# A change to a kernel

A Trainium2 kernel in Tile for eight cores. Each change is traced through the code before it is run; then its result is given, and at the end why.

## The inputs

From the reference program:

~~~python
kernel_name = 'mk_vit_tower_cls_d1_tok_img256_3e24b0'
~~~

The reference program's inputs, by name, type and shape, before any split over the cores:

~~~text
x: bfloat16 [32, 256, 64, 64]
cls_tok: bfloat16 [1, 1, 256]
L0_tok_ln_q_w: bfloat16 [256]
L0_tok_ln_q_b: bfloat16 [256]
L0_tok_Wq: bfloat16 [256, 256]
L0_tok_ln_kv_w: bfloat16 [256]
L0_tok_ln_kv_b: bfloat16 [256]
L0_tok_Wkv: bfloat16 [512, 256]
L0_tok_proj_w: bfloat16 [256, 256]
L0_tok_proj_b: bfloat16 [256]
L0_attn_W_ih: bfloat16 [256, 256]
L0_attn_W_hh: bfloat16 [256, 256]
L0_attn_b_ih: bfloat16 [256]
L0_attn_b_hh: bfloat16 [256]
L0_ffn_router_w: bfloat16 [8, 256]
L0_ffn_w1: bfloat16 [8, 256, 256]
L0_ffn_b1: bfloat16 [8, 256]
L0_ffn_w2: bfloat16 [8, 256, 256]
L0_ffn_b2: bfloat16 [8, 256]
~~~

## The kernel

This version passes the check below.

~~~python
import numpy as np
import concourse.bass as bass
import concourse.tile as tile
from concourse import mybir
AF = mybir.ActivationFunctionType
OP = mybir.AluOpType
AX = mybir.AxisListType
F32 = mybir.dt.float32
BF = mybir.dt.bfloat16
NG = 8
BIG = 1.0e30
def input_shard_spec():
    return {"x": (None, None, ("core_a", "core_b", "hbm"), None)}
def _consts():
    ident = np.eye(128, dtype=np.float32)
    pool = np.zeros((128, 8), np.float32)
    tok = np.arange(128)
    pool[tok, 2 * (tok // 32) + (tok % 8) // 4] = 1.0 / 16
    row = np.arange(128)
    p2 = (row // 8) % 2
    mask_l = np.zeros((128, 128), np.float32)
    mask_l[0, :] = np.where(p2 == 0, -BIG, 0)
    mask_l[1, :] = np.where(p2 == 1, -BIG, 0)
    px2 = (tok % 8) // 4
    mask_r = np.zeros((128, 128), np.float32)
    mask_r[0, :] = px2 != 0
    mask_r[1, :] = px2 != 1
    hm = np.zeros((128, 4), np.float32)
    hm[row, row // 32] = 1.0
    ones2 = np.zeros((128, 128), np.float32)
    ones2[0:2, :] = 1.0
    return np.concatenate([ident, pool, mask_l, mask_r, hm, ones2], axis=1).astype(np.float32)
def kernel(tc, ins, outs):
    nc = tc.nc
    out = outs[0]
    V, S, G, PE = nc.vector, nc.scalar, nc.gpsimd, nc.tensor
    x = ins["x"]
    carr = _consts()
    NCST = carr.shape[1]
    cdram = nc.inline_tensor(carr)
    from contextlib import ExitStack
    with ExitStack() as es:
        const = es.enter_context(tc.sbuf_pool(name="const", bufs=1))
        wrk = es.enter_context(tc.sbuf_pool(name="wrk", bufs=2))
        sml = es.enter_context(tc.sbuf_pool(name="sml", bufs=3))
        ps = es.enter_context(tc.psum_pool(name="ps", bufs=1))
        def mm_ps(shape, dt=F32, tag="mm", bufs=3):
            return ps.tile(shape, dt, name="p_" + tag, tag=tag, bufs=bufs)
        cst = const.tile([128, NCST], BF, name="cst")
        G.dma_start(cst[:], cdram[:, :])
        o = 0
        ident = cst[:, 0:128]
        poolm = cst[:, 128:136]
        mask_l = cst[:, 136:264]
        mask_r = cst[:, 264:392]
        hmask = cst[:, 392:396]
        ones2 = cst[:, 396:524]
        xg = []
        for g in range(NG):
            t = wrk.tile([128, 2, 4, 512], BF, name="x", bufs=3)
            xg.append(t)
        def load_x(g):
            for ch in range(2):
                src = x[4 * g:4 * g + 4, ch * 128:(ch + 1) * 128, :, :].rearrange("i c r w -> c i (r w)")
                nc.sync.dma_start(xg[g][:, ch, :, :], src)
        load_x(0)
        def bload(name, n=128, eng=None):
            t = const.tile([n, 256], BF, name="b_" + name)
            (eng or S).dma_start(t[:], ins[name].partition_broadcast(n) if False else ins[name][:].unsqueeze(0).broadcast_to([n, 256]))
            return t
        wq_n = const.tile([128, 2, 256], BF, name="wq_n")
        S.dma_start(wq_n[:], ins["L0_tok_Wq"][:, :].rearrange("(a p) c -> p a c", p=128))
        wkv_n = const.tile([128, 4, 256], BF, name="wkv_n")
        S.dma_start(wkv_n[:], ins["L0_tok_Wkv"][:, :].rearrange("(a p) c -> p a c", p=128))
        lqw = bload("L0_tok_ln_q_w")
        lqb = bload("L0_tok_ln_q_b")
        lkw = bload("L0_tok_ln_kv_w")
        lkb = bload("L0_tok_ln_kv_b")
        pjb = bload("L0_tok_proj_b")
        pj_n = const.tile([128, 2, 256], BF, name="pj_n")
        S.dma_start(pj_n[:], ins["L0_tok_proj_w"][:, :].rearrange("(a p) c -> p a c", p=128))
        wih_n = const.tile([128, 2, 256], BF, name="wih_n")
        S.dma_start(wih_n[:], ins["L0_attn_W_ih"][:, :].rearrange("(a p) c -> p a c", p=128))
        whh_n = const.tile([128, 2, 256], BF, name="whh_n")
        S.dma_start(whh_n[:], ins["L0_attn_W_hh"][:, :].rearrange("(a p) c -> p a c", p=128))
        brow = const.tile([128, 256], BF, name="brow")
        V.memset(brow[:], 0.0)
        S.dma_start(brow[0:1, :], ins["L0_attn_b_ih"][:].unsqueeze(0))
        S.dma_start(brow[1:2, :], ins["L0_attn_b_hh"][:].unsqueeze(0))
        rw_n = const.tile([8, 256], BF, name="rw_n")
        S.dma_start(rw_n[:], ins["L0_ffn_router_w"][:, :])
        clsb = const.tile([32, 256], BF, name="clsb")
        S.dma_start(clsb[:], ins["cls_tok"][:, :, :].rearrange("a b c -> (a b) c").broadcast_to([32, 256]))
        for g in range(1, NG):
            load_x(g)
        b2p = const.tile([128, 256], BF, name="b2p")
        V.memset(b2p[:], 0.0)
        S.dma_start(b2p[0:8, :], ins["L0_ffn_b2"][:, :])
        b1_n = const.tile([8, 256], BF, name="b1_n")
        S.dma_start(b1_n[:], ins["L0_ffn_b1"][:, :])
        w1 = const.tile([128, 8, 2, 256], BF, name="w1")
        w2 = const.tile([128, 8, 2, 256], BF, name="w2")
        nc.sync.dma_start(w1[:].rearrange("p e a f -> p (e a) f"), ins["L0_ffn_w1"][:, :, :].rearrange("e (a p) f -> p (e a) f", p=128))
        nc.sync.dma_start(w2[:].rearrange("p e a f -> p (e a) f"), ins["L0_ffn_w2"][:, :, :].rearrange("e (a p) f -> p (e a) f", p=128))
        neghalf = const.tile([128, 16], F32, name="neghalf")
        V.memset(neghalf[:], -0.5)
        onescol = const.tile([128, 1], BF, name="onescol")
        V.memset(onescol[:], 1.0 / 256)
        def fold(dst, src, w_b, scale):
            t = wrk.tile([128, 256], F32, name="fold_t")
            V.tensor_tensor(t[:], src, w_b[:], OP.mult)
            s = sml.tile([128, 1], F32, name="fold_s")
            V.tensor_reduce(s[:], t[:], AX.X, OP.add)
            V.tensor_scalar(s[:], s[:], -1.0 / 256, None, OP.mult)
            V.tensor_scalar(dst, t[:], s[:], scale, OP.add, OP.mult)
        def bias_col(dst, src, b_b, scale):
            t = wrk.tile([128, 256], F32, name="fold_t")
            V.tensor_tensor(t[:], src, b_b[:], OP.mult)
            V.tensor_reduce(dst, t[:], AX.X, OP.add)
            if scale != 1.0:
                V.tensor_scalar(dst, dst, scale, None, OP.mult)
        def wtrans(name, src):
            dst = const.tile([128, 2, 256], BF, name=name)
            p = mm_ps([128, 2, 256], BF)
            for a in range(2):
                for ch in range(2):
                    PE.transpose(p[:, ch, a * 128:(a + 1) * 128], src[:, a, ch * 128:(ch + 1) * 128], ident)
            V.tensor_copy(dst[:], p[:])
            return dst
        wq_f = const.tile([128, 2, 256], BF, name="wq_f")
        wk_f = const.tile([128, 2, 256], BF, name="wk_f")
        wv_f = const.tile([128, 2, 256], BF, name="wv_f")
        qb = const.tile([128, 2], F32, name="qb")
        vb = const.tile([128, 2], F32, name="vb")
        for a in range(2):
            fold(wq_f[:, a, :], wq_n[:, a, :], lqw, 1.0 / 16)
            fold(wk_f[:, a, :], wkv_n[:, a, :], lkw, 1.0)
            fold(wv_f[:, a, :], wkv_n[:, 2 + a, :], lkw, 1.0)
            bias_col(qb[:, a:a + 1], wq_n[:, a, :], lqb, 1.0 / 16)
            bias_col(vb[:, a:a + 1], wkv_n[:, 2 + a, :], lkb, 1.0)
        wqT = wtrans("wqT", wq_f)
        wvT = wtrans("wvT", wv_f)
        pjT = wtrans("pjT", pj_n)
        wihT = wtrans("wihT", wih_n)
        whhT = wtrans("whhT", whh_n)
        rwT = const.tile([128, 2, 8], BF, name="rwT")
        b1T = const.tile([128, 2, 8], F32, name="b1T")
        p = mm_ps([128, 4, 8], BF)
        for ch in range(2):
            PE.transpose(p[:, ch, :], rw_n[:, ch * 128:(ch + 1) * 128], ident[0:8, 0:8])
            PE.transpose(p[:, 2 + ch, :], b1_n[:, ch * 128:(ch + 1) * 128], ident[0:8, 0:8])
        V.tensor_copy(rwT[:], p[:, 0:2, :])
        V.tensor_copy(b1T[:], p[:, 2:4, :])
        atx = []
        for i in range(2):
            t = const.tile([128, 16, 64], BF, name=f"atx{i}")
            G.memset(t[:], 0.0)
            atx.append(t)
        cwp = []
        for i in range(2):
            t = const.tile([128, 128], BF, name=f"cwp{i}")
            G.memset(t[:], 0.0)
            cwp.append(t)
        def ln_stats(src, n):
            st = sml.tile([128, 6], F32, name="bnst")
            V.bn_stats(st[:n, :], src)
            mv = sml.tile([128, 2], F32, name="bnmv")
            V.bn_aggr(mv[:n, :], st[:n, :])
            ve = sml.tile([128, 1], F32, name="bnve")
            V.tensor_scalar(ve[:n, :], mv[:n, 1:2], 1e-5, None, OP.add)
            rs = sml.tile([128, 1], F32, name="bnrs")
            G.tensor_tensor(rs[:n, :], ve[:n, :], neghalf[:n, 0:1], OP.pow)
            return mv, rs
        def ln_apply(dst, src, n):
            mv, rs = ln_stats(src, n)
            V.tensor_scalar(dst, src, mv[:n, 0:1], rs[:n, :], OP.subtract, OP.mult)
        def transpose_rows(dst, src, n):
            p = mm_ps([128, 2, 128], BF)
            for ch in range(2):
                PE.transpose(p[:, ch, 0:n], src[:n, ch * 128:(ch + 1) * 128], ident[0:n, 0:n])
            S.copy(dst, p[:, :, 0:n])
        def rnn_pre(xnT, n):
            rp = ps.tile([128, 2, 128], F32, name="p_rnn", tag="rnn", bufs=1)
            first = True
            for oh in range(2):
                PE.matmul(rp[:, oh, 0:n], brow[:, oh * 128:(oh + 1) * 128], ones2[:, 0:n], start=first, stop=False, skip_group_check=True)
                first = False
                for ch in range(2):
                    PE.matmul(rp[:, oh, 0:n], wihT[:, ch, oh * 128:(oh + 1) * 128], xnT[:, ch, 0:n], start=False, stop=False, skip_group_check=True)
            return rp
        def rnn_steps(rp, hT, h_prev, nsteps, w):
            for t in range(nsteps):
                sl = slice(t * w, (t + 1) * w)
                if h_prev is not None:
                    for oh in range(2):
                        for kh in range(2):
                            PE.matmul(rp[:, oh, sl], whhT[:, kh, oh * 128:(oh + 1) * 128], h_prev[:, kh, :], start=False, stop=True, skip_group_check=True)
                S.activation(hT[:, :, sl], rp[:, :, sl], AF.Tanh)
                h_prev = hT[:, :, sl]
            return h_prev
        last_exp = [None]
        def post_rnn(h0, hT, n, ynT_dst, cwt, acc0):
            hp = mm_ps([128, 256], BF)
            for kh in range(2):
                PE.transpose(hp[:n, kh * 128:(kh + 1) * 128], hT[:, kh, 0:n], ident)
            h1 = wrk.tile([128, 256], F32, name="h1")
            V.tensor_tensor(h1[:n, :], hp[:n, :], h0, OP.add)
            yn = wrk.tile([128, 256], BF, name="yn")
            ln_apply(yn[:n, :], h1[:n, :], n)
            G.tensor_tensor(acc0[:n, :], h1[:n, :], yn[:n, :], OP.add)
            transpose_rows(ynT_dst, yn, n)
            lp = mm_ps([128, 8])
            for ch in range(2):
                PE.matmul(lp[:n, :], ynT_dst[:, ch, :], rwT[:, ch, :], start=ch == 0, stop=ch == 1)
            lg = sml.tile([128, 8], F32, name="lg")
            V.tensor_copy(lg[:n, :], lp[:n, :])
            m8 = sml.tile([128, 8], F32, name="m8")
            V.max(m8[:n, :], lg[:n, :])
            d = sml.tile([128, 8], F32, name="lgd")
            V.tensor_scalar(d[:n, :], lg[:n, :], m8[:n, 0:1], None, OP.subtract)
            e = sml.tile([128, 8], F32, name="lge")
            z = sml.tile([128, 1], F32, name="lgz")
            last_exp[0] = S.activation(e[:n, :], d[:n, :], AF.Exp, accum_out=z[:n, :])
            em = sml.tile([128, 8], F32, name="lgem")
            V.scalar_tensor_tensor(em[:n, :], lg[:n, :], m8[:n, 1:2], e[:n, :], OP.is_ge, OP.mult)
            s2 = sml.tile([128, 1], F32, name="lgs2")
            V.tensor_reduce(s2[:n, :], em[:n, :], AX.X, OP.add)
            V.scalar_tensor_tensor(s2[:n, :], z[:n, :], 1e-12, s2[:n, :], OP.mult, OP.max)
            V.reciprocal(s2[:n, :], s2[:n, :])
            V.tensor_scalar(cwt[:n, :], em[:n, :], s2[:n, :], None, OP.mult)
        cls_xn = const.tile([32, 256], BF, name="cls_xn")
        ln_apply(cls_xn[:], clsb[:], 32)
        cls_xnT = const.tile([128, 2, 32], BF, name="cls_xnT")
        transpose_rows(cls_xnT[:], cls_xn, 32)
        rpc = rnn_pre(cls_xnT[:], 32)
        cls_hT = const.tile([128, 2, 32], BF, name="cls_hT")
        rnn_steps(rpc, cls_hT, None, 32, 1)
        ynT = [const.tile([128, 2, 256], BF, name=f"ynT{c}") for c in range(4)]
        cwts = [const.tile([128, 8], F32, name=f"cw{g}") for g in range(NG + 1)]
        accs = [const.tile([128, 256], F32, name=f"acc{g}") for g in range(NG + 1)]
        ynT_cls = const.tile([128, 2, 32], BF, name="ynT_cls")
        post_rnn(clsb[:], cls_hT, 32, ynT_cls[:], cwts[NG], accs[NG])
        h_prev = None
        for g in range(NG):
            X = xg[g]
            def xtile(buf, t, ch):
                return buf[:, ch * 16 + t, :]
            xr = wrk.tile([128, 32, 128], BF, name="xr")
            xin = X[:].rearrange("c a i (p r) -> c (a i p) r", p=2).rearrange("c n (s w) -> c n s w", s=4)
            xou = xr[:].rearrange("c (n b) (k s e) -> c n (b k) s e", b=2, k=4, s=4)
            for n in range(16):
                V.tensor_copy(xou[:, n], xin[:, n].rearrange("c s (q e) -> c q s e", e=8))
            x2 = wrk.tile([128, 32, 128], BF, name="x2")
            for ch in range(2):
                sl = slice(ch * 16, ch * 16 + 16)
                G.tensor_tensor(x2[:, sl, :], xr[:, sl, :], xr[:, sl, :], OP.mult)
            X = xr
            xt = wrk.tile([128, 16, 256], BF, name="xt")
            stp = mm_ps([128, 16, 2])
            rfp = mm_ps([128, 2, 128])
            for q4 in range(4):
                xp = mm_ps([128, 4, 256], BF, tag="xt", bufs=2)
                for tt in range(4):
                    t = q4 * 4 + tt
                    for ch in range(2):
                        PE.transpose(xp[:, tt, ch * 128:(ch + 1) * 128], xtile(X, t, ch), ident)
                V.tensor_copy(xt[:, q4 * 4:(q4 + 1) * 4, :], xp[:])
            for t in range(16):
                for ch in range(2):
                    PE.matmul(rfp[:, ch, t * 8:(t + 1) * 8], xt[:, t, ch * 128:(ch + 1) * 128], poolm, start=(t == 0 and ch == 0), stop=True, skip_group_check=True)
            for t in range(16):
                for ch in range(2):
                    PE.matmul(stp[:, t, 0:1], xtile(X, t, ch), onescol[:], start=(t == 0 and ch == 0), stop=ch == 1, skip_group_check=True)
                for ch in range(2):
                    PE.matmul(stp[:, t, 1:2], xtile(x2, t, ch), onescol[:], start=False, stop=ch == 1, skip_group_check=True)
            sts = sml.tile([128, 16, 2], F32, name="sts")
            V.tensor_copy(sts[:], stp[:])
            msq = sml.tile([128, 16], F32, name="msq")
            V.tensor_tensor(msq[:], sts[:, :, 0], sts[:, :, 0], OP.mult)
            V.scalar_tensor_tensor(msq[:], sts[:, :, 1], 1e-5, msq[:], OP.add, OP.subtract)
            rstd = sml.tile([128, 16], F32, name="rstd")
            G.tensor_tensor(rstd[:], msq[:], neghalf[:], OP.pow)
            rf = wrk.tile([128, 2, 128], BF, name="rf")
            S.copy(rf[:], rfp[:])
            rtp = mm_ps([128, 256], BF)
            for ch in range(2):
                PE.transpose(rtp[:, ch * 128:(ch + 1) * 128], rf[:, ch, :], ident)
            rfb = wrk.tile([128, 256], F32, name="rfb")
            V.tensor_tensor(rfb[:], rtp[:], pjb[:], OP.add)
            _, rq = ln_stats(rtp[:], 128)
            qp = mm_ps([128, 256])
            for ch in range(2):
                PE.matmul(qp[:], rf[:, ch, :], wqT[:, ch, :], start=ch == 0, stop=ch == 1)
            qs = wrk.tile([128, 256], BF, name="qs")
            S.activation(qs[:], qp[:], AF.Copy, scale=rq[:])
            qtp = mm_ps([128, 2, 128], BF)
            for a in range(2):
                PE.transpose(qtp[:, a, :], qs[:, a * 128:(a + 1) * 128], ident)
            T = wrk.tile([128, 2, 128, 8], BF, name="T")
            for a in range(2):
                qblk = wrk.tile([128, 128, 4], BF, name="qblk")
                V.scalar_tensor_tensor(qblk[:], qtp[:, a, :].unsqueeze(2).broadcast_to([128, 128, 4]), qb[:, a:a + 1],
                                       hmask.unsqueeze(1).broadcast_to([128, 128, 4]), OP.add, OP.mult)
                for ch in range(2):
                    tp = mm_ps([128, 128, 4])
                    PE.matmul(tp[:], wk_f[:, a, ch * 128:(ch + 1) * 128], qblk[:], start=True, stop=True)
                    S.copy(T[:, ch, :, a * 4:(a + 1) * 4], tp[:])
            sp = ps.tile([128, 16, 64], F32, name="p_st", tag="st", bufs=1)
            for t in range(16):
                for ch in range(2):
                    PE.matmul(sp[:, t, :], xtile(X, t, ch), T[:, ch, t * 8:(t + 1) * 8, :].rearrange("c p h -> c (p h)"), start=(t % 8 == 0 and ch == 0), stop=ch == 1, skip_group_check=True)
            sc = wrk.tile([128, 16, 16], BF, name="sc")
            for k in range(4):
                r = slice(32 * k, 32 * k + 32)
                V.tensor_tensor(sc[r, :, :], sp[r, :, 16 * k:16 * k + 16], rstd[r, :].unsqueeze(2).broadcast_to([32, 16, 16]), OP.mult)
            sq = mm_ps([128, 2, 128])
            for pk in range(2):
                PE.matmul(sq[:, pk, :], sc[:, pk * 8:(pk + 1) * 8, :].rearrange("p t f -> p (t f)"), ident, start=pk == 0, stop=False, skip_group_check=True)
                PE.matmul(sq[:, pk, :], mask_l, mask_r, start=False, stop=True, skip_group_check=True)
            sqv = sq[:].rearrange("p k (q f) -> p (k q) f", f=32)
            mx = sml.tile([128, 8], F32, name="mx")
            V.tensor_reduce(mx[:], sqv, AX.X, OP.max)
            dd = wrk.tile([128, 8, 32], F32, name="dd")
            V.tensor_tensor(dd[:], sqv, mx[:].unsqueeze(2).broadcast_to([128, 8, 32]), OP.subtract)
            ee = wrk.tile([128, 8, 32], BF, name="ee")
            S.activation(ee[:], dd[:], AF.Exp)
            sm = sml.tile([128, 8], F32, name="sm")
            V.tensor_reduce(sm[:], ee[:], AX.X, OP.add)
            V.reciprocal(sm[:], sm[:])
            aa = wrk.tile([128, 8, 32], BF, name="aa")
            V.tensor_tensor(aa[:], ee[:], sm[:].unsqueeze(2).broadcast_to([128, 8, 32]), OP.mult)
            atp = mm_ps([128, 16, 16], BF)
            for pk in range(2):
                PE.transpose(atp[:, pk * 8:(pk + 1) * 8, :].rearrange("p t f -> p (t f)"), aa[:, pk * 4:(pk + 1) * 4, :].rearrange("p q f -> p (q f)"), ident)
            AT = atx[g % 2]
            for k in range(4):
                r = slice(32 * k, 32 * k + 32)
                V.tensor_tensor(AT[r, :, 16 * k:16 * k + 16], atp[r, :, :], rstd[r, :].unsqueeze(2).broadcast_to([32, 16, 16]), OP.mult)
            z = wrk.tile([128, 2, 8, 128], BF, name="z")
            for ch in range(2):
                for hf in range(2):
                    zp = mm_ps([128, 8, 64])
                    for t8 in range(8):
                        t = hf * 8 + t8
                        PE.matmul(zp[:, t8, :], xt[:, t, ch * 128:(ch + 1) * 128], AT[:, t, :], start=t8 == 0, stop=True, skip_group_check=True)
                    S.copy(z[:, ch, :, hf * 64:(hf + 1) * 64].rearrange("c h p -> c p h"), zp[:].rearrange("c t (p h) -> c (t p) h", h=8))
            op = mm_ps([128, 256])
            for ch in range(2):
                for h in range(8):
                    PE.matmul(op[:, h * 32:(h + 1) * 32], z[:, ch, h, :], wvT[:, ch, h * 32:(h + 1) * 32], start=(ch == 0 and h == 0), stop=ch == 1, skip_group_check=True)
            os_ = wrk.tile([128, 256], BF, name="os")
            S.copy(os_[:], op[:])
            otp = mm_ps([128, 2, 128], BF)
            for a in range(2):
                PE.transpose(otp[:, a, :], os_[:, a * 128:(a + 1) * 128], ident)
            oT = wrk.tile([128, 2, 128], BF, name="oT")
            for a in range(2):
                S.activation(oT[:, a, :], otp[:, a, :], AF.Identity, bias=vb[:, a:a + 1])
            pp = mm_ps([128, 256])
            for a in range(2):
                PE.matmul(pp[:], oT[:, a, :], pjT[:, a, :], start=a == 0, stop=a == 1)
            h0 = wrk.tile([128, 256], F32, name="h0")
            V.tensor_tensor(h0[:], pp[:], rfb[:], OP.add)
            xn = wrk.tile([128, 256], BF, name="xn")
            ln_apply(xn[:], h0[:], 128)
            xnT = wrk.tile([128, 2, 128], BF, name="xnT")
            transpose_rows(xnT[:], xn, 128)
            rp = rnn_pre(xnT[:], 128)
            hT = wrk.tile([128, 2, 128], BF, name="hT")
            h_prev = rnn_steps(rp, hT, h_prev, 4, 32)
            post_rnn(h0[:], hT, 128, ynT[g // 2][:, :, (g % 2) * 128:(g % 2) * 128 + 128], cwts[g], accs[g])
        def ffn(yT, n, tiles):
            hs = wrk.tile([128, 8, 2, 256], BF, name="hs")
            for e in range(8):
                for fh in range(2):
                    hp = mm_ps([128, 256])
                    for ch in range(2):
                        PE.matmul(hp[:, 0:n], w1[:, e, ch, fh * 128:(fh + 1) * 128], yT[:, ch, 0:n], start=ch == 0, stop=ch == 1)
                    ai = S.activation(hs[:, e, fh, 0:n], hp[:, 0:n], AF.Gelu, bias=b1T[:, fh, e:e + 1])
                    tc.add_manual_dep(ai.ins, last_exp[0].ins.name, mybir.DependencyInfo(mybir.DependencyClass.NoSync, mybir.DependencyReason.DATA), reason="act table")
            for (g, o0, m) in tiles:
                cp = cwp[g % 2]
                V.tensor_copy(cp[:m, 0:8], cwts[g][:m, :])
                ctp = mm_ps([128, 128], BF)
                PE.transpose(ctp[:, 0:m], cp[:m, :], ident[:m, :m])
                cT = wrk.tile([128, 128], BF, name="cT")
                S.copy(cT[:, 0:m], ctp[:, 0:m])
                bp = mm_ps([128, 256])
                PE.matmul(bp[:m, :], cT[:, 0:m], b2p[:], start=True, stop=True)
                acc = accs[g]
                V.tensor_tensor(acc[:m, :], bp[:m, :], acc[:m, :], OP.add)
                res = wrk.tile([128, 256], BF, name="res")
                for e in range(8):
                    yp = mm_ps([128, 256], tag="xt", bufs=2)
                    for fh in range(2):
                        PE.matmul(yp[:m, :], hs[:, e, fh, o0:o0 + m], w2[:, e, fh, :], start=fh == 0, stop=fh == 1)
                    dst = res if e == 7 else acc
                    V.scalar_tensor_tensor(dst[:m, :], yp[:m, :], cwts[g][:m, e:e + 1], acc[:m, :], OP.mult, OP.add)
                if g == NG:
                    nc.sync.dma_start(out[:, 0, :], res[:m, :])
                else:
                    every = wrk.tile([128, 8, 256], BF, name="every")
                    with tc.collective(replica_groups=[list(range(8))], shared_outs=[every[:]], sems=1) as cc:
                        (recv,) = cc.sems
                        inc = cc.remote_dma_broadcast_einops(every[:], res[:], remote_sem=recv, repeat="R p f -> S p R f")
                        cc.wait_inc(recv, inc, acquire=[every[:]])
                    for t in range(4):
                        nc.sync.dma_start(out[4 * g + t, 1:257, :].rearrange("(r q) c -> q r c", q=32), every[32 * t:32 * t + 32, :, :])
        ffn(ynT_cls, 32, [(NG, 0, 32)])
        for c in range(4):
            ffn(ynT[c], 256, [(2 * c, 0, 128), (2 * c + 1, 128, 128)])
~~~

## The check

Each version is built for the chip and then run in the instruction-level simulator with its race detector on. The run must end, and the outputs must be finite and agree with the reference within bounds. A version can fail by a data race, a semaphore race, a deadlock, NaN or inf, wrong values, a read of memory that it has not written, or a refusal by the build. The simulator fills memory that was never written with NaN and refuses most reads of bytes that still belong to an earlier tile. Tile gives a tile its slot at its first write; tiles of one tag take their slots in the order in which the code first writes them, while other ready work may be reordered; a deadlock over slots is found when the kernel is built. The race detector takes semaphore waits and drains, with what follows from them, as order. Queue order serves between TensorE's matmuls and transposes, except in the row-tile case below; on another engine it does not order a compute instruction's write after an earlier compute instruction's read, whatever the distance. It also counts as data races, when nothing orders them, two engines on one PSUM bank and 32-partition quadrant, reads included; two matmuls from different row tiles of one tiling mode into one bank and quadrant; and two Pool instructions in which different Q7 cores both read or both write the same 16 partitions, the cores being counted from each operand's start partition. A wait on an engine's compute instruction covers its earlier compute instructions. Most reads of SBUF or PSUM bytes last written under another tensor's name are refused, padding included.

## Change 1, to the kernel above

~~~diff
--- before.py
+++ after.py
@@ -44,7 +44,7 @@
         wrk = es.enter_context(tc.sbuf_pool(name="wrk", bufs=2))
         sml = es.enter_context(tc.sbuf_pool(name="sml", bufs=3))
         ps = es.enter_context(tc.psum_pool(name="ps", bufs=1))
-        def mm_ps(shape, dt=F32, tag="mm", bufs=3):
+        def mm_ps(shape, dt=F32, tag="c", bufs=2):
             return ps.tile(shape, dt, name="p_" + tag, tag=tag, bufs=bufs)
         cst = const.tile([128, NCST], BF, name="cst")
         G.dma_start(cst[:], cdram[:, :])
@@ -127,6 +127,8 @@
                     PE.transpose(p[:, ch, a * 128:(a + 1) * 128], src[:, a, ch * 128:(ch + 1) * 128], ident)
             V.tensor_copy(dst[:], p[:])
             return dst
+        hmf = const.tile([128, 4], F32, name="hmf")
+        V.tensor_copy(hmf[:], hmask)
         wq_f = const.tile([128, 2, 256], BF, name="wq_f")
         wk_f = const.tile([128, 2, 256], BF, name="wk_f")
         wv_f = const.tile([128, 2, 256], BF, name="wv_f")
@@ -140,6 +142,10 @@
             bias_col(vb[:, a:a + 1], wkv_n[:, 2 + a, :], lkb, 1.0)
         wqT = wtrans("wqT", wq_f)
         wvT = wtrans("wvT", wv_f)
+        wk_e = const.tile([128, 2, 4, 256], BF, name="wk_e")
+        for a in range(2):
+            for j in range(4):
+                V.tensor_scalar(wk_e[:, a, j, :], wk_f[:, a, :], hmf[:, j:j + 1], None, OP.mult)
         pjT = wtrans("pjT", pj_n)
         wihT = wtrans("wihT", wih_n)
         whhT = wtrans("whhT", whh_n)
@@ -240,37 +246,44 @@
         accs = [const.tile([128, 256], F32, name=f"acc{g}") for g in range(NG + 1)]
         ynT_cls = const.tile([128, 2, 32], BF, name="ynT_cls")
         post_rnn(clsb[:], cls_hT, 32, ynT_cls[:], cwts[NG], accs[NG])
-        h_prev = None
-        for g in range(NG):
+        state = {"h_prev": None}
+        def xtile(buf, t, ch):
+            return buf[:, ch * 16 + t, :]
+        def stage_a(g, ctx):
             X = xg[g]
-            def xtile(buf, t, ch):
-                return buf[:, ch * 16 + t, :]
-            xr = wrk.tile([128, 32, 128], BF, name="xr")
+            xr = wrk.tile([128, 32, 128], BF, name="xr", bufs=3)
             xin = X[:].rearrange("c a i (p r) -> c (a i p) r", p=2).rearrange("c n (s w) -> c n s w", s=4)
             xou = xr[:].rearrange("c (n b) (k s e) -> c n (b k) s e", b=2, k=4, s=4)
             for n in range(16):
                 V.tensor_copy(xou[:, n], xin[:, n].rearrange("c s (q e) -> c q s e", e=8))
+                if n % 4 == 3:
+                    yield
             x2 = wrk.tile([128, 32, 128], BF, name="x2")
             for ch in range(2):
                 sl = slice(ch * 16, ch * 16 + 16)
                 G.tensor_tensor(x2[:, sl, :], xr[:, sl, :], xr[:, sl, :], OP.mult)
-            X = xr
-            xt = wrk.tile([128, 16, 256], BF, name="xt")
-            stp = mm_ps([128, 16, 2])
-            rfp = mm_ps([128, 2, 128])
+            yield
+            xt = wrk.tile([128, 16, 256], BF, name="xt", bufs=3)
+            rfp = mm_ps([128, 2, 128], tag="ab")
             for q4 in range(4):
                 xp = mm_ps([128, 4, 256], BF, tag="xt", bufs=2)
                 for tt in range(4):
                     t = q4 * 4 + tt
                     for ch in range(2):
-                        PE.transpose(xp[:, tt, ch * 128:(ch + 1) * 128], xtile(X, t, ch), ident)
+                        PE.transpose(xp[:, tt, ch * 128:(ch + 1) * 128], xtile(xr, t, ch), ident)
                 V.tensor_copy(xt[:, q4 * 4:(q4 + 1) * 4, :], xp[:])
+                yield
             for t in range(16):
                 for ch in range(2):
                     PE.matmul(rfp[:, ch, t * 8:(t + 1) * 8], xt[:, t, ch * 128:(ch + 1) * 128], poolm, start=(t == 0 and ch == 0), stop=True, skip_group_check=True)
+            yield
+            rf = wrk.tile([128, 2, 128], BF, name="rf")
+            S.copy(rf[:], rfp[:])
+            yield
+            stp = mm_ps([128, 16, 2], tag="ab")
             for t in range(16):
                 for ch in range(2):
-                    PE.matmul(stp[:, t, 0:1], xtile(X, t, ch), onescol[:], start=(t == 0 and ch == 0), stop=ch == 1, skip_group_check=True)
+                    PE.matmul(stp[:, t, 0:1], xtile(xr, t, ch), onescol[:], start=(t == 0 and ch == 0), stop=ch == 1, skip_group_check=True)
                 for ch in range(2):
                     PE.matmul(stp[:, t, 1:2], xtile(x2, t, ch), onescol[:], start=False, stop=ch == 1, skip_group_check=True)
             sts = sml.tile([128, 16, 2], F32, name="sts")
@@ -278,41 +291,54 @@
             msq = sml.tile([128, 16], F32, name="msq")
             V.tensor_tensor(msq[:], sts[:, :, 0], sts[:, :, 0], OP.mult)
             V.scalar_tensor_tensor(msq[:], sts[:, :, 1], 1e-5, msq[:], OP.add, OP.subtract)
-            rstd = sml.tile([128, 16], F32, name="rstd")
+            rstd = sml.tile([128, 16], F32, name="rstd", bufs=4)
             G.tensor_tensor(rstd[:], msq[:], neghalf[:], OP.pow)
-            rf = wrk.tile([128, 2, 128], BF, name="rf")
-            S.copy(rf[:], rfp[:])
-            rtp = mm_ps([128, 256], BF)
+            ctx.update(xr=xr, xt=xt, rf=rf, rstd=rstd)
+            yield
+        def stage_b(g, ctx):
+            xr, rf, rstd = ctx["xr"], ctx["rf"], ctx["rstd"]
+            rtp = mm_ps([128, 256], BF, tag="ab")
             for ch in range(2):
                 PE.transpose(rtp[:, ch * 128:(ch + 1) * 128], rf[:, ch, :], ident)
-            rfb = wrk.tile([128, 256], F32, name="rfb")
+            rfb = wrk.tile([128, 256], F32, name="rfb", bufs=4)
             V.tensor_tensor(rfb[:], rtp[:], pjb[:], OP.add)
             _, rq = ln_stats(rtp[:], 128)
-            qp = mm_ps([128, 256])
+            yield
+            qp = mm_ps([128, 256], tag="ab")
             for ch in range(2):
                 PE.matmul(qp[:], rf[:, ch, :], wqT[:, ch, :], start=ch == 0, stop=ch == 1)
             qs = wrk.tile([128, 256], BF, name="qs")
             S.activation(qs[:], qp[:], AF.Copy, scale=rq[:])
-            qtp = mm_ps([128, 2, 128], BF)
+            yield
+            qtp = mm_ps([128, 2, 128], BF, tag="ab")
             for a in range(2):
                 PE.transpose(qtp[:, a, :], qs[:, a * 128:(a + 1) * 128], ident)
+            qT = wrk.tile([128, 2, 128], BF, name="qT")
+            for a in range(2):
+                V.tensor_scalar(qT[:, a, :], qtp[:, a, :], qb[:, a:a + 1], None, OP.add)
+            yield
             T = wrk.tile([128, 2, 128, 8], BF, name="T")
             for a in range(2):
-                qblk = wrk.tile([128, 128, 4], BF, name="qblk")
-                V.scalar_tensor_tensor(qblk[:], qtp[:, a, :].unsqueeze(2).broadcast_to([128, 128, 4]), qb[:, a:a + 1],
-                                       hmask.unsqueeze(1).broadcast_to([128, 128, 4]), OP.add, OP.mult)
-                for ch in range(2):
-                    tp = mm_ps([128, 128, 4])
-                    PE.matmul(tp[:], wk_f[:, a, ch * 128:(ch + 1) * 128], qblk[:], start=True, stop=True)
-                    S.copy(T[:, ch, :, a * 4:(a + 1) * 4], tp[:])
-            sp = ps.tile([128, 16, 64], F32, name="p_st", tag="st", bufs=1)
-            for t in range(16):
-                for ch in range(2):
-                    PE.matmul(sp[:, t, :], xtile(X, t, ch), T[:, ch, t * 8:(t + 1) * 8, :].rearrange("c p h -> c (p h)"), start=(t % 8 == 0 and ch == 0), stop=ch == 1, skip_group_check=True)
+                for ch in range(2):
+                    tp = mm_ps([128, 4, 128], tag="ab")
+                    for j in range(4):
+                        PE.matmul(tp[:, j, :], wk_e[:, a, j, ch * 128:(ch + 1) * 128], qT[:, a, :], start=j == 0, stop=True, skip_group_check=True)
+                    S.copy(T[:, ch, :, a * 4:(a + 1) * 4].rearrange("c p h -> c h p"), tp[:])
+                    yield
             sc = wrk.tile([128, 16, 16], BF, name="sc")
-            for k in range(4):
-                r = slice(32 * k, 32 * k + 32)
-                V.tensor_tensor(sc[r, :, :], sp[r, :, 16 * k:16 * k + 16], rstd[r, :].unsqueeze(2).broadcast_to([32, 16, 16]), OP.mult)
+            for hf in range(2):
+                sp = mm_ps([128, 8, 64], tag="st", bufs=1)
+                for t8 in range(8):
+                    t = hf * 8 + t8
+                    for ch in range(2):
+                        PE.matmul(sp[:, t8, :], xtile(xr, t, ch), T[:, ch, t * 8:(t + 1) * 8, :].rearrange("c p h -> c (p h)"), start=(t8 == 0 and ch == 0), stop=ch == 1, skip_group_check=True)
+                for k in range(4):
+                    r = slice(32 * k, 32 * k + 32)
+                    V.tensor_tensor(sc[r, hf * 8:hf * 8 + 8, :], sp[r, :, 16 * k:16 * k + 16], rstd[r, hf * 8:hf * 8 + 8].unsqueeze(2).broadcast_to([32, 8, 16]), OP.mult)
+                yield
+            ctx.update(sc=sc, rfb=rfb)
+        def stage_c(g, ctx):
+            xt, sc, rstd, rfb = ctx["xt"], ctx["sc"], ctx["rstd"], ctx["rfb"]
             sq = mm_ps([128, 2, 128])
             for pk in range(2):
                 PE.matmul(sq[:, pk, :], sc[:, pk * 8:(pk + 1) * 8, :].rearrange("p t f -> p (t f)"), ident, start=pk == 0, stop=False, skip_group_check=True)
@@ -322,13 +348,16 @@
             V.tensor_reduce(mx[:], sqv, AX.X, OP.max)
             dd = wrk.tile([128, 8, 32], F32, name="dd")
             V.tensor_tensor(dd[:], sqv, mx[:].unsqueeze(2).broadcast_to([128, 8, 32]), OP.subtract)
+            yield
             ee = wrk.tile([128, 8, 32], BF, name="ee")
-            S.activation(ee[:], dd[:], AF.Exp)
+            last_exp[0] = S.activation(ee[:], dd[:], AF.Exp)
+            yield
             sm = sml.tile([128, 8], F32, name="sm")
             V.tensor_reduce(sm[:], ee[:], AX.X, OP.add)
             V.reciprocal(sm[:], sm[:])
             aa = wrk.tile([128, 8, 32], BF, name="aa")
             V.tensor_tensor(aa[:], ee[:], sm[:].unsqueeze(2).broadcast_to([128, 8, 32]), OP.mult)
+            yield
             atp = mm_ps([128, 16, 16], BF)
             for pk in range(2):
                 PE.transpose(atp[:, pk * 8:(pk + 1) * 8, :].rearrange("p t f -> p (t f)"), aa[:, pk * 4:(pk + 1) * 4, :].rearrange("p q f -> p (q f)"), ident)
@@ -336,6 +365,7 @@
             for k in range(4):
                 r = slice(32 * k, 32 * k + 32)
                 V.tensor_tensor(AT[r, :, 16 * k:16 * k + 16], atp[r, :, :], rstd[r, :].unsqueeze(2).broadcast_to([32, 16, 16]), OP.mult)
+            yield
             z = wrk.tile([128, 2, 8, 128], BF, name="z")
             for ch in range(2):
                 for hf in range(2):
@@ -344,36 +374,70 @@
                         t = hf * 8 + t8
                         PE.matmul(zp[:, t8, :], xt[:, t, ch * 128:(ch + 1) * 128], AT[:, t, :], start=t8 == 0, stop=True, skip_group_check=True)
                     S.copy(z[:, ch, :, hf * 64:(hf + 1) * 64].rearrange("c h p -> c p h"), zp[:].rearrange("c t (p h) -> c (t p) h", h=8))
+                    yield
             op = mm_ps([128, 256])
             for ch in range(2):
                 for h in range(8):
                     PE.matmul(op[:, h * 32:(h + 1) * 32], z[:, ch, h, :], wvT[:, ch, h * 32:(h + 1) * 32], start=(ch == 0 and h == 0), stop=ch == 1, skip_group_check=True)
             os_ = wrk.tile([128, 256], BF, name="os")
             S.copy(os_[:], op[:])
+            yield
             otp = mm_ps([128, 2, 128], BF)
             for a in range(2):
                 PE.transpose(otp[:, a, :], os_[:, a * 128:(a + 1) * 128], ident)
             oT = wrk.tile([128, 2, 128], BF, name="oT")
             for a in range(2):
                 S.activation(oT[:, a, :], otp[:, a, :], AF.Identity, bias=vb[:, a:a + 1])
+            yield
             pp = mm_ps([128, 256])
             for a in range(2):
                 PE.matmul(pp[:], oT[:, a, :], pjT[:, a, :], start=a == 0, stop=a == 1)
             h0 = wrk.tile([128, 256], F32, name="h0")
             V.tensor_tensor(h0[:], pp[:], rfb[:], OP.add)
+            ctx.update(h0=h0)
+            yield
+        def stage_d(g, ctx):
+            h0 = ctx["h0"]
             xn = wrk.tile([128, 256], BF, name="xn")
             ln_apply(xn[:], h0[:], 128)
+            yield
             xnT = wrk.tile([128, 2, 128], BF, name="xnT")
             transpose_rows(xnT[:], xn, 128)
             rp = rnn_pre(xnT[:], 128)
+            yield
             hT = wrk.tile([128, 2, 128], BF, name="hT")
-            h_prev = rnn_steps(rp, hT, h_prev, 4, 32)
+            hp = state["h_prev"]
+            for t in range(4):
+                sl = slice(t * 32, (t + 1) * 32)
+                if hp is not None:
+                    for oh in range(2):
+                        for kh in range(2):
+                            PE.matmul(rp[:, oh, sl], whhT[:, kh, oh * 128:(oh + 1) * 128], hp[:, kh, :], start=False, stop=True, skip_group_check=True)
+                S.activation(hT[:, :, sl], rp[:, :, sl], AF.Tanh)
+                hp = hT[:, :, sl]
+                yield
+            state["h_prev"] = hp
             post_rnn(h0[:], hT, 128, ynT[g // 2][:, :, (g % 2) * 128:(g % 2) * 128 + 128], cwts[g], accs[g])
+            yield
+        stages = [stage_a, stage_b, stage_c, stage_d]
+        ctxs = [dict() for _ in range(NG)]
+        for step in range(NG + 3):
+            live = []
+            for k in (3, 2, 1, 0):
+                g = step - k
+                if 0 <= g < NG:
+                    live.append(stages[k](g, ctxs[g]))
+            while live:
+                for it in list(live):
+                    try:
+                        next(it)
+                    except StopIteration:
+                        live.remove(it)
         def ffn(yT, n, tiles):
             hs = wrk.tile([128, 8, 2, 256], BF, name="hs")
             for e in range(8):
                 for fh in range(2):
-                    hp = mm_ps([128, 256])
+                    hp = mm_ps([128, 256], tag="ab")
                     for ch in range(2):
                         PE.matmul(hp[:, 0:n], w1[:, e, ch, fh * 128:(fh + 1) * 128], yT[:, ch, 0:n], start=ch == 0, stop=ch == 1)
                     ai = S.activation(hs[:, e, fh, 0:n], hp[:, 0:n], AF.Gelu, bias=b1T[:, fh, e:e + 1])
~~~

### Trace

1. The diff, hunk by hunk.
 - `mm_ps` default tag goes from "mm" with 3 buffers to "c" with 2.
 - New const tile `hmf` [128,4] F32, copied from `hmask`.
 - New const tile `wk_e` [128,2,4,256] BF, written from `wk_f` and `hmf`.
 - The group loop becomes generators `stage_a` to `stage_d`. `xr` and `xt` get `bufs=3`. `rfp` and `stp` move to PSUM tag "ab".
 - `rstd` and `rfb` get `bufs=4`. `qblk` goes and `qT` comes; `tp` becomes [128,4,128]; `sp` becomes two [128,8,64] tiles in tag "st".
 - `stage_c` gains yields and sets `last_exp[0]`; `h0` goes through `ctx`.
 - `stage_d` inlines the RNN steps; a driver interleaves the four stages over 11 steps.
 - `hp` in `ffn` moves to "ab".

2. PSUM banks. Before: "mm" 3, "rnn" 1, "xt" 2, and `p_st` [128,16,64] F32 = 4096 B = 2 banks; 8 in all. After: "c" 2, "ab" 2, "xt" 2, "rnn" 1, and "st" 8·64·4 = 2048 B = 1; again 8. Every tile in "ab" and "c" is at most 2 KiB: `tp` is 4·128·4 = 2048 B and `zp` 8·64·4 = 2048 B. PSUM fits exactly.

3. `hmf` and `wk_e`. `V.tensor_copy(hmf[:], hmask)` reads `cst`, filled by `G.dma_start`, and `wk_f` is filled by `fold` for both `a` before the `wk_e` loop. Pointer scalar `hmf[:, j:j+1]` is fp32 [128,1] in SBUF, a legal form. Writer precedes reader under the right names.

4. Is the algebra of `T` kept? Old: T[c,p,h] sums wk_f[row,c]·(q+qb)·hm[row,h] over rows. New: the mask sits in `wk_e[:, a, j, :]`, and `qT` holds q+qb. The same sum results. `tp[:, j, :]` is written with `start=j == 0`; the Trainium skill's PSUM page says the first clears the bank's bits and later matmuls overwrite clear elements, and columns 0–127, 128–255, 256–383 and 384–511 are disjoint. The copy `rearrange("c p h -> c h p")` matches [128,4,128]. Values hold.

5. Can `sp` halves go wrong? For hf=1, t8=0 gives t=8, reads `T[:, ch, 64:72, :]`, starts a fresh bank, and writes `sc[r, 8:16, :]` with `rstd[r, 8:16]`. Both halves of `sc` are written before `stage_c` reads it a step later. Closed.

6. Is there a slot cycle in "ab"? Each `stage_b` tile (`rtp`, `qp`, `qtp`, four `tp`) is written and fully read inside its own segment. `rfp` is first written in the tenth segment of `stage_a` and released by `S.copy(rf[:], rfp[:])` in the eleventh. `stage_b` has seven segments that use "ab", so by round 10 it has finished with the tag. In "c", `sq`, `atp`, `zp`, `op`, `otp`, `pp` and the tiles of `post_rnn` are local to a segment. "xt" holds only `xp`, then `yp`. Code order always frees a slot before the next first write, so no cycle.

7. Cross-stage SBUF lifetimes. Step 0: only A(0). Step 3: D(0), C(1), B(2), A(3). `xt` is live for groups 1, 2, 3: three, with bufs 3. `xr` is live for groups 2, 3: bufs 3. `rf` groups 2, 3: bufs 2. `rstd` 1, 2, 3: bufs 4. `sc` 1, 2: bufs 2. `h0` 0, 1: bufs 2; D(0) finishes before C(2) writes its `h0` in step 4. `rq` ("bnrs", 3) is read the round after it is made, with at most `xn`'s statistics beside it. `hT` of the previous group is read through `state["h_prev"]`, bufs 2. Last step 10: D(7) alone. No name outlives its slots.

8. `last_exp[0]` is overwritten by `stage_c`, but D(7)'s `post_rnn` writes it last, before any `ffn` reads it. Closed.

9. Does SBUF hold the larger pools? The growth in `xr`, `xt`, `rfb`, `wk_e` and `qT` is about 23 KiB, so the total is due, with sizes padded to 32 B per partition.
 const: `cst` 1056, `wq_n` 1024, `wkv_n` 2048, five broadcast rows 2560, `pj_n`/`wih_n`/`whh_n` 3072, `brow`/`rw_n`/`clsb`/`b2p`/`b1_n` 2560, `w1`+`w2` 16384, `neghalf`+`onescol` 96, three folded weights 3072, `qb`+`vb` 64, five transposes 5120, `rwT`+`b1T` 96, `atx` 4096, `cwp` 512, cls tiles 768, `ynT` 4096, `cwts` 288, `accs` 9216, `ynT_cls` 128, `hmf` 32, `wk_e` 4096. Sum 60384.
 wrk: `x` 24576, `xr` 24576, `xt` 24576, `x2` 16384, `hs` 16384, `T` 8192, `z` 8192, `every` 8192, `rfb` 4096, `fold_t`/`h1`/`dd`/`h0` 8192, and `yn`, `rf`, `qs`, `qT`, `sc`, `ee`, `aa`, `os`, `oT`, `xn`, `xnT`, `hT`, `res` 1024 each = 13312, `cT` 512. Sum 157184.
 sml: twelve 32 B tags × 3 = 1152, `sts` 384, `msq` 192, `rstd` 256, `mx`+`sm` 192. Sum 2176.
 Total 219744 B = 214.6 KiB.

10. Against the limit. The Trainium skill's SBUF page gives 224 KiB active less 16 KiB of DMA-descriptor scratch, 208 KiB = 212992 B. The sum is over by 6752 B. Does the old kernel fit by the same count? Removing 8192 (`xr`), 8192 (`xt`), 2048 (`rfb`), 1024 (`qT`), 4128 (`wk_e`, `hmf`) and 64 (`rstd`), and adding `qblk` 2048, gives 198144 B, which fits with room. All three pools enter one `ExitStack` and stay open to the end, so `hs` and `every` cannot reuse the bytes of `xr` or `xt`.

11. Weighing. Order, slots, banks and values all close. The space sum exceeds the usable partition by 6.6 KiB, on every schedule and before any run. The remaining doubt is whether the allocator really withholds the full 16 KiB scratch. The forecast is a refusal by the build for lack of SBUF.

Verdict before the run: the build refuses it (chance of passing: 25 in 100).

### Result

The version was refused by the build.

~~~text
ValueError: Not enough space for pool "wrk" with 153.5 kb per partition, max_allocated=0 in MemoryType.SB. There was 148.875 kb per partition left
Pool allocated at kernel.py:52
~~~

## Trying a fix

Steps 9 and 10 found it: the 153.5 kb of "wrk" is step 9's 157184 B. The 148.875 kb left is 152448 B, short by 4736 B, and "sml" still needs 2176 B. Only `stage_a` uses `x2`, so its second 8192 B slot can go.

~~~diff
--- before.py
+++ after.py
@@ -259,5 +259,5 @@
                 if n % 4 == 3:
                     yield
-            x2 = wrk.tile([128, 32, 128], BF, name="x2")
+            x2 = wrk.tile([128, 32, 128], BF, name="x2", bufs=1)
             for ch in range(2):
                 sl = slice(ch * 16, ch * 16 + 16)
~~~

The pool "wrk" falls to 148992 B, and 3456 B then remain for the 2176 B of "sml". The next group's `G.tensor_tensor` into `x2` waits for the `stp` matmuls of the group before, which come earlier in code order and need nothing later, so no slot cycle arises. The other lifetimes keep their slots. What remains is a fault in the staged code that the refusal hid, such as a race or a wrong value. Chance of passing: 85 in 100.

The patched version passed the check.

The run confirms that the version now builds and passes the simulated check; it was not run on a chip. The patch cures the fault by lowering the space demanded. It gives up one overlap: the next group's squares in `x2` must wait for this group's `stp` matmuls. By step 7's count of two live groups, `xr` with two slots would also free 8192 B, but no run tested that.

## Why change 1 failed

The rule comes from the message: a pool's summed slots must fit the bytes left per partition when it is allocated. `const` and `wrk` stay open together in one `ExitStack`, so what the first takes is lost to the second. Before the change, two slots each for `xr`, `xt` and `rfb`, with `qblk` in place of `qT`, kept `wrk` at 139776 B. Without `wk_e` and `hmf`, `const` was 4128 B smaller.

On a chip. The build refuses this version, so no program exists and nothing reaches a chip.

The trace in hindsight. The forecast was right, and for the real cause. Steps 9 and 10 decided it, and both hold on that point: the sum of one and the limit of the other. The doubt of step 11, whether the full 16 KiB scratch is withheld, is settled to within 160 B: the space left plus the counted `const` of 60384 B is 212832 B, against the 212992 B of step 10. The printed lines do not account for those 160 B, and the patched version passed with more room than that. The chance of 25 was high for a sum 6752 B over the limit.

To carry over. When a pipelining change raises `bufs` on large tiles or adds constant tables, add up every tag's padded size times its buffers over all pools open at once, and compare with the usable partition, about 208 KiB here.
